# A change to a kernel

A Trainium2 kernel in Tile. Each change is traced through the code before it is run; then its result is given, and at the end why.

## The kernel

This version passes the check below.

~~~python
import math
from contextlib import ExitStack
import concourse.bass as bass
import concourse.tile as tile
from concourse import mybir
from concourse._compat import with_exitstack
from concourse.masks import make_identity
F32 = mybir.dt.float32
F32R = mybir.dt.float32r
AF = mybir.ActivationFunctionType
ALU = mybir.AluOpType
AX = mybir.AxisListType
P = 128
HD = 16
HP = 32
KS = 4 * HD
HG = 4
EPS_LN = 1e-5
EPS = 1e-6
Q_B = 128.0
ROPE_BASE = 10000.0
TWO_PI_HI = 6.28125
TWO_PI_LO = 2.0 * math.pi - 6.28125
ROUND = 1.5 * 2.0**23
SIN_MAX = 3.1415925
@with_exitstack
def xattn_ffn(
    ctx: ExitStack,
    tc: tile.TileContext,
    x: bass.AP,
    ctxT: bass.AP,
    pos: bass.AP,
    wq: bass.AP,
    wkv: bass.AP,
    wout: bass.AP,
    bout: bass.AP,
    wfcT: bass.AP,
    wprojT: bass.AP,
    out: bass.AP,
):
    nc = tc.nc
    B, S, D = x.shape
    C = ctxT.shape[1]
    F = wfcT.shape[1]
    NT = S // P
    NTT = B * NT
    KD, KC, KF = D // P, C // P, F // P
    NH = D // HD
    NG = NH // HG
    NS = 4
    NU = NT * HG // 2
    LEAD = 12
    NES = 4
    VS = HD + 1
    FB = F // 512
    PSUM = bass.MemoryType.PSUM
    const = ctx.enter_context(tc.tile_pool(name="const", bufs=1))
    big = ctx.enter_context(tc.tile_pool(name="big", bufs=1))
    small = ctx.enter_context(tc.tile_pool(name="small", bufs=4))
    dram = ctx.enter_context(tc.tile_pool(name="dram", bufs=1, space=bass.MemoryType.DRAM))
    x_sb = big.tile([P, NTT, D], F32, name="x_sb")
    wq_sb = big.tile([P, KD, D], F32, name="wq_sb", tag="w0")
    wkv_sb = big.tile([P, KC, 2 * D], F32, name="wkv_sb", tag="w1")
    wout_sb = big.tile([P, KD, D], F32, name="wout_sb")
    bout_sb = const.tile([P, D], F32, name="bout_sb")
    wfc_d = dram.tile([D, F], F32, name="wfc_d")
    wproj_d = dram.tile([F, D], F32, name="wproj_d")
    q_st = big.tile([P, NS, 2, S], F32R, name="q_st", tag="w2")
    k_st = big.tile([P, NS, 2, S], F32R, name="k_st", tag="w3")
    q_d = [dram.tile([4 * D, S], F32, name=f"q_d{b}") for b in range(B)]
    k_d = [dram.tile([4 * D, S], F32, name=f"k_d{b}") for b in range(B)]
    av_d = [dram.tile([NG * P, S], F32, name=f"av_d{b}") for b in range(B)]
    rden_d = [dram.tile([NH, S], F32, name=f"rden_d{b}") for b in range(B)]
    trig_d = [dram.tile([P, 2, S], F32, name=f"trig_d{b}") for b in range(B)]
    attn = ExitStack()
    apool = attn.enter_context(tc.tile_pool(name="apool", bufs=2))
    ps_s = attn.enter_context(tc.tile_pool(name="ps_s", bufs=3, space=PSUM))
    ps_v = attn.enter_context(tc.tile_pool(name="ps_v", bufs=1, space=PSUM))
    ps_t = attn.enter_context(tc.tile_pool(name="ps_t", bufs=1, space=PSUM))
    ordered = {
        mybir.EngineType.PE,
        mybir.EngineType.DVE,
        mybir.EngineType.Activation,
        mybir.EngineType.SP,
    }
    order = tc.manual_schedule(engines=ordered)
    order.__enter__()
    def load_x(b, t0=0, n=NT):
        nc.sync.dma_start(
            x_sb[:, b * NT + t0 : b * NT + t0 + n, :],
            x[b, t0 * P : (t0 + n) * P, :].rearrange("(t p) d -> p t d", p=P),
        )
    ctx_tiles = {}
    def load_ctx(b):
        ctx_tiles[b] = apool.tile([P, KC, S], F32, name=f"c_sb{b}", tag="c_sb", bufs=1)
        nc.sync.dma_start(ctx_tiles[b], ctxT[b].rearrange("(k p) s -> p k s", p=P))
    def load_columns(dst, w, c0, c1):
        nc.sync.dma_start(dst[:, :, c0:c1], w[:, c0:c1].rearrange("(k p) n -> p k n", p=P))
    def load_pos(b):
        p = apool.tile([P, S], F32, name=f"pos{b}", tag="wch", bufs=3)
        nc.sync.dma_start(
            p, pos[:, b * S : (b + 1) * S].unsqueeze(0).to_broadcast([P // 2, 2, S])
        )
        return p
    posb = [load_pos(0)]
    load_x(0, 0, 2)
    load_x(0, 2, 2)
    load_columns(wq_sb, wq, 0, P)
    load_ctx(0)
    load_columns(wkv_sb, wkv, 0, P)
    load_columns(wq_sb, wq, P, D)
    load_columns(wkv_sb, wkv, P, 2 * D)
    nc.sync.dma_start(bout_sb, bout.to_broadcast([P, D]))
    ident = const.tile([P, P], F32, name="ident")
    make_identity(nc, ident)
    ones = const.tile([P, P], F32, name="ones")
    nc.gpsimd.memset(ones, 1.0)
    mhalf = const.tile([P, NT], F32, name="mhalf")
    nc.gpsimd.memset(mhalf, -0.5)
    col = const.tile([P, 2], F32, name="col")
    for n in range(2):
        row = apool.tile([P, P], F32, name=f"row{n}", tag="avs")
        if n == 0:
            r3 = row.rearrange("p (h i a) -> p h i a", i=4, a=2)
            for i in range(4):
                nc.gpsimd.memset(r3[:, :, i, :], ROPE_BASE ** (-i / 4.0))
        else:
            r3 = row.rearrange("p (h j r) -> p h j r", j=2, r=HD // 2)
            for j in range(2):
                nc.gpsimd.memset(r3[:, :, j, :], 2.0 * j - 1.0)
        nc.vector.tensor_tensor(row, row, ident, ALU.mult)
        nc.vector.tensor_reduce(col[:, n : n + 1], row, AX.X, ALU.add)
    mparts = []
    for i in range(2):
        mp = apool.tile([P, NT, P], F32, name=f"mparts{i}", tag=f"mparts{i}", bufs=1)
        nc.gpsimd.memset(mp, 0.0)
        mparts.append(mp)
    sel_col = const.tile([P, 2], F32, name="sel_col")
    nc.vector.tensor_reduce(
        sel_col,
        ident.rearrange("p (h c) -> p h c", h=2)[:, :, 0:4].rearrange(
            "p h (l r) -> p r h l", r=2
        ),
        AX.XY,
        ALU.add,
    )
    sel = const.tile([P, 2, P], F32R, name="sel")
    for r in range(2):
        nc.vector.tensor_scalar(sel[:, r, :], ones, sel_col[:, r : r + 1], None, ALU.mult)
    VW = NH * VS + HD
    va = []
    for i in range(2):
        va_i = apool.tile([P, NT, VW], F32, name=f"va{i}", tag=f"va{i}", bufs=1)
        nc.gpsimd.memset(va_i, 1.0)
        va.append(va_i)
    def rstd(var, scale, eps, n, name):
        r = small.tile([P, n], F32, name=name, tag=f"rstd{n}")
        nc.gpsimd.tensor_scalar(r, var, scale, eps, ALU.mult, ALU.add)
        nc.gpsimd.tensor_tensor(r, r, mhalf[:, :n], ALU.pow)
        return r
    trig = big.tile([P, 2, 2, S], F32, name="trig", tag="w5")
    def trig_table(b, pb, e):
        ang = apool.tile([P, 2, S], F32, name=f"ang{b}", tag="es", bufs=NES)
        e.tensor_scalar(ang[:, 0, :], pb, col[:, 0:1], math.pi / 2, ALU.mult, ALU.add)
        e.tensor_scalar(ang[:, 1, :], pb, col[:, 0:1], col[:, 1:2], ALU.mult, ALU.mult)
        for n in range(2):
            a = ang[:, n, :]
            turns = apool.tile([P, S], F32, name=f"turns{b}_{n}", tag="avs")
            e.tensor_scalar(turns, a, 0.5 / math.pi, ROUND, ALU.mult, ALU.add)
            e.tensor_scalar(turns, turns, ROUND, None, ALU.subtract)
            for part in (TWO_PI_HI, TWO_PI_LO):
                if e is nc.vector:
                    e.scalar_tensor_tensor(a, turns, -part, a, ALU.mult, ALU.add)
                else:
                    turn = apool.tile([P, S], F32, name=f"turn{b}_{n}_{part}", tag="low", bufs=1)
                    e.tensor_scalar(turn, turns, part, None, ALU.mult)
                    e.tensor_tensor(a, a, turn, ALU.subtract)
            e.tensor_scalar(a, a, SIN_MAX, -SIN_MAX, ALU.min, ALU.max)
        return ang
    def trig_sin(b, ang):
        if b == 0:
            nc.scalar.activation(trig[:, 0, :, :], ang, AF.Sin)
        else:
            nc.scalar.activation(ang, ang, AF.Sin)
            nc.sync.dma_start(trig_d[b], ang)
    def load_trig(b):
        nc.sync.dma_start(trig[:, b % 2, :, :], trig_d[b])
    prologue = [True]
    later = {}
    def put_off(s, f):
        later.setdefault(s, []).append(f)
    def bank(name):
        if prologue[0]:
            return ps_s.tile([P, 2, S], F32, name=name, tag="s")[:, 0, :]
        return ps_t.tile([P, S], F32, name=name, tag="t")
    norms = {}
    def norm1(b, t):
        if t == 0:
            norms[b] = [small.tile([P, NT, 2], F32, name=f"mv1_{b}", tag="mv1")]
        mv = norms[b][0]
        st = small.tile([P, 6], F32, name=f"st1_{b}_{t}", tag="st1")
        nc.vector.bn_stats(st, x_sb[:, b * NT + t, :])
        nc.vector.bn_aggr(mv[:, t, :], st)
        if t == NT - 1:
            norms[b].append(rstd(mv[:, :, 1], 1.0, EPS_LN, NT, f"r1_{b}"))
    xh, xT = {}, {}
    def normed(b, t):
        tt = b * NT + t
        mv, r = norms[b]
        xh[b, t] = apool.tile([P, D], F32, name=f"xh{tt}", tag="xh")
        nc.vector.tensor_scalar(
            xh[b, t], x_sb[:, tt, :], mv[:, t, 0:1], r[:, t : t + 1], ALU.subtract, ALU.mult
        )
        nc.gpsimd.tensor_tensor(x_sb[:, tt, :], x_sb[:, tt, :], bout_sb, ALU.add)
    def tokens(b, t, s):
        if t == 0:
            xT[b] = big.tile([P, KD, S], F32, name=f"xT{b}", tag="w4")
        tp = bank(f"xtp{b}_{t}")
        for k in range(KD):
            nc.tensor.transpose(
                tp[:, k * P : (k + 1) * P], xh[b, t][:, k * P : (k + 1) * P], ident
            )
        put_off(
            s + 1,
            lambda: nc.scalar.copy(
                xT[b][:, :, t * P : (t + 1) * P], tp.rearrange("p (k n) -> p k n", k=KD)
            ),
        )
    SWAP = [(p // HD) * HD + (p + HD // 2) % HD for p in range(32)]
    def heads(b, n, what, s):
        name = f"{what}{b}_{n}"
        p = bank(f"{what}p{b}_{n}")
        src, w, kk = (xT[b], wq_sb, KD) if what == "q" else (ctx_tiles[b], wkv_sb, KC)
        for k in range(kk):
            nc.tensor.matmul(
                p, w[:, k, n * P : (n + 1) * P], src[:, k, :], start=k == 0, stop=k == kk - 1
            )
        e = nc.vector if prologue[0] else nc.gpsimd
        rot = apool.tile([P, S], F32, name=f"rot_{name}", tag="rot")
        oth = apool.tile([P, S], F32, name=f"oth_{name}", tag="oth")
        high = apool.tile([P, S], F32R, name=f"sh_{name}", tag="sh")
        low = apool.tile([P, S], F32, name=f"sl_{name}", tag="sl")
        dst = (q_d if what == "q" else k_d)[b][n * 4 * P : (n + 1) * 4 * P, :]
        rows = dst.rearrange("(p k) s -> k p s", k=4)
        def turn():
            nc.scalar.copy(rot, p)
            nc.vector.stream_shuffle(oth, p, SWAP)
            e.tensor_tensor(oth, oth, trig[:, b % 2, 1, :], ALU.mult)
            e.tensor_tensor(rot, rot, trig[:, b % 2, 0, :], ALU.mult)
            e.tensor_tensor(rot, rot, oth, ALU.add)
        def split():
            nc.scalar.copy(high, rot)
            e.tensor_tensor(low, rot, high.bitcast(F32), ALU.subtract)
        def store(part, blocks):
            for i in blocks:
                nc.sync.dma_start(rows[i], part)
        hs, ls = ((0, 2), (1, 3)) if what == "q" else ((0, 1), (2, 3))
        put_off(s + 1, turn)
        put_off(s + 4, split)
        put_off(s + 5, lambda: store(high.bitcast(F32), hs))
        put_off(s + 6, lambda: store(low, ls))
    def values(b, t, s):
        p = bank(f"vp{b}_{t}")
        for k in range(KC):
            nc.tensor.matmul(
                p,
                ctx_tiles[b][:, k, t * P : (t + 1) * P],
                wkv_sb[:, k, D : 2 * D],
                start=k == 0,
                stop=k == KC - 1,
            )
        put_off(
            s + 1,
            lambda: nc.scalar.copy(
                va[b % 2][:, t, 0 : NH * VS].rearrange("p (h d) -> p h d", d=VS)[:, :, 0:HD],
                p.rearrange("p (h d) -> p h d", d=HD),
            ),
        )
    def load_stacks(i):
        b, g = divmod(i, NG)
        r0 = g * HG * KS
        for st, d in ((k_st, k_d), (q_st, q_d)):
            nc.sync.dma_start(
                st[:, i % NS, :, :].bitcast(F32),
                d[b][r0 : r0 + HG * KS, :].rearrange("(r p) s -> p r s", p=P),
            )
    half_rows = [slice(h * KS, (h + 1) * KS) for h in range(2)]
    mx = {}
    mrows = {}
    def logits(i, u):
        t, r = divmod(u, 2)
        lp = ps_s.tile([P, 2, S], F32, name=f"lp{i}_{u}", tag="s")
        for h, rows in enumerate(half_rows):
            nc.tensor.matmul(
                lp[:, h, :],
                q_st[rows, i % NS, r, t * P : (t + 1) * P],
                k_st[rows, i % NS, r, :],
                start=True,
                stop=True,
            )
        return lp
    def maxima(i, u, lp):
        t, r = divmod(u, 2)
        if u == 0:
            mx[i] = small.tile([P, NT, 2, 2], F32, name=f"mx{i}", tag="mx")
        nc.vector.tensor_reduce(mx[i][:, t, :, r], lp, AX.X, ALU.max, negate=True)
        if u == NU - 1:
            mp = mparts[i % 2].rearrange("p t (h c) -> p t h c", h=2)
            high = mp[:, :, :, 0:2]
            nc.vector.tensor_copy(high.bitcast(F32R), mx[i])
            nc.vector.tensor_tensor(
                mp[:, :, :, 2:4].bitcast(F32R), mx[i], high, ALU.subtract
            )
    def place_maxima(i, s):
        tp = bank(f"mtp{i}")
        for t in range(NT):
            nc.tensor.transpose(tp[:, t * P : (t + 1) * P], mparts[i % 2][:, t, :], ident)
        def post():
            mrows[i] = apool.tile([P, S], F32R, name=f"mrows{i}", tag="mrows")
            nc.scalar.copy(mrows[i], tp)
        put_off(s + 1, post)
    def exponentials(i, u):
        c, r = divmod(u, 2)
        sp = ps_s.tile([P, 2, S], F32, name=f"sp{i}_{u}", tag="s")
        for h, rows in enumerate(half_rows):
            nc.tensor.matmul(
                sp[:, h, :],
                k_st[rows, i % NS, r, c * P : (c + 1) * P],
                q_st[rows, i % NS, r, :],
                start=True,
                stop=False,
            )
        for h, rows in enumerate(half_rows):
            nc.tensor.matmul(
                sp[:, h, :], sel[rows, r, :], mrows[i][rows, :], start=False, stop=True
            )
        es = apool.tile([P, 2, S], F32, name=f"es{i}_{u}", tag="es", bufs=NES)
        nc.scalar.activation(es, sp, AF.Exp, scale=1.0 / math.sqrt(HD))
        return es
    def weigh(i, c, es, av):
        b, g = divmod(i, NG)
        for r in range(2):
            for h in range(2):
                j = 2 * r + h
                v0 = (g * HG + j) * VS
                nc.tensor.matmul(
                    av[j * HP : (j + 1) * HP, :],
                    va[b % 2][:, c, v0 : v0 + HP],
                    es[r][:, h, :],
                    start=c == 0,
                    stop=c == NT - 1,
                )
    aT = {}
    def attended(i, av, s):
        b, g = divmod(i, NG)
        n = g // 2
        avs = apool.tile([P, S], F32, name=f"avs{i}", tag="avs")
        nc.scalar.copy(avs, av)
        nc.sync.dma_start(av_d[b][g * P : (g + 1) * P, :], avs)
        if g == 0:
            aT[b] = big.tile([P, KD, S], F32, name=f"aT{b}", tag="aT", bufs=2)
        if g % 2 == 0:
            return
        rows = av_d[b][n * 2 * P : (n + 1) * 2 * P, :].rearrange("(h r) s -> h r s", r=HP)
        W = 2 * HG * S // P
        den = small.tile([P, W], F32, name=f"den{i}", tag="den", bufs=2)
        rec = rden_d[b][n * 2 * HG : (n + 1) * 2 * HG, :]
        def fetch():
            nc.sync.dma_start(den, rows[:, HD, :].rearrange("h (q w) -> h q w", w=W))
            nc.sync.dma_start(aT[b][:, n, :], rows[:, 0:HD, :])
        def invert():
            nc.vector.reciprocal(den, den)
            nc.sync.dma_start(rec.rearrange("h (q w) -> (h q) w", w=W), den)
        def spread():
            rb = big.tile([P, S], F32, name=f"rb{i}", tag="rb")
            nc.sync.dma_start(rb, rec.unsqueeze(1).to_broadcast([2 * HG, HD, S]))
            nc.gpsimd.tensor_tensor(aT[b][:, n, :], aT[b][:, n, :], rb, ALU.mult)
        put_off(s + 2, fetch)
        put_off(s + 5, invert)
        put_off(s + 7, spread)
    def projected(b, t, p):
        for k in range(KD):
            nc.tensor.matmul(
                p,
                aT[b][:, k, t * P : (t + 1) * P],
                wout_sb[:, k, :],
                start=k == 0,
                stop=k == KD - 1,
            )
        tt = b * NT + t
        return lambda: nc.vector.tensor_tensor(x_sb[:, tt, :], p, x_sb[:, tt, :], ALU.add)
    NW = F // P
    wsums = const.tile([P, 2 * NW], F32, name="wsums")
    gam_fc = const.tile([P, 3], F32, name="gam_fc")
    gam_pr = const.tile([P, 3], F32, name="gam_pr")
    def chunk(c):
        if c < NW:
            k, n = divmod(c, FB)
            rows, cols = slice(k * P, (k + 1) * P), slice(n * 512, (n + 1) * 512)
            return wfcT[rows, cols], wfc_d[rows, cols], gam_fc
        rows = slice((c - NW) * P, (c - NW + 1) * P)
        return wprojT[rows, :], wproj_d[rows, :], gam_pr
    def sum_chunk(c, s):
        w = apool.tile([P, D], F32, name=f"wm{c}", tag="wch", bufs=3)
        nc.sync.dma_start(w, chunk(c)[0])
        put_off(
            s + 6,
            lambda: nc.vector.tensor_reduce(
                wsums[:, c : c + 1], w, AX.X, ALU.add, apply_absolute_value=True
            ),
        )
    def sign_chunk(c, s):
        w = apool.tile([P, D], F32, name=f"ws{c}", tag="wch", bufs=3)
        src, dst, gam = chunk(c)
        nc.sync.dma_start(w, src)
        low = apool.tile([P, D], F32, name=f"low{c}", tag="low", bufs=1)
        nc.gpsimd.tensor_scalar(low, w, gam[:, 2:3], None, ALU.is_lt)
        nc.gpsimd.tensor_scalar(w, w, gam[:, 1:2], None, ALU.is_gt)
        nc.gpsimd.tensor_tensor(w, w, low, ALU.subtract)
        put_off(s + 6, lambda: nc.sync.dma_start(dst, w))
    def mean_abs(layer, gam, s):
        total = small.tile([P, 1], F32, name=f"total{layer}", tag="total")
        nc.vector.tensor_reduce(
            total, wsums[:, layer * NW : (layer + 1) * NW], AX.X, ALU.add
        )
        gp = bank(f"gp{layer}")
        nc.tensor.matmul(gp[:, 0:1], ones, total, start=True, stop=True)
        def post():
            nc.vector.tensor_scalar(gam[:, 0:1], gp[:, 0:1], 1.0 / (F * D), None, ALU.mult)
            nc.vector.tensor_scalar(gam[:, 1:2], gam[:, 0:1], EPS, 0.5, ALU.add, ALU.mult)
            nc.vector.tensor_scalar(gam[:, 2:3], gam[:, 1:2], -1.0, None, ALU.mult)
        put_off(s + 1, post)
    n_groups = B * NG
    def run(s):
        for f in later.pop(s, []):
            f()
    for t in range(NT):
        norm1(0, t)
    for b in range(1, B):
        posb.append(load_pos(b))
    trig_sin(0, trig_table(0, posb[0], nc.vector))
    normed(0, 0)
    normed(0, 1)
    s0 = -1000
    steps = [
        lambda s: heads(0, 0, "k", s),
        lambda s: tokens(0, 0, s),
        lambda s: tokens(0, 1, s),
        lambda s: tokens(0, 2, s),
        lambda s: tokens(0, 3, s),
        None,
        lambda s: heads(0, 0, "q", s),
        lambda s: values(0, 0, s),
        lambda s: values(0, 1, s),
        lambda s: heads(0, 1, "k", s),
        lambda s: values(0, 2, s),
        lambda s: values(0, 3, s),
        lambda s: heads(0, 1, "q", s),
    ]
    for n, step in enumerate(steps):
        run(s0)
        if step:
            step(s0)
        if n in (1, 2):
            normed(0, n + 1)
        s0 += 1
    angs = [trig_table(b, posb[b], nc.vector if b < 3 else nc.gpsimd) for b in range(1, B)]
    for n in range(4):
        run(s0)
        s0 += 1
    load_stacks(0)
    load_x(1)
    for n in range(4):
        run(s0)
        s0 += 1
    assert not later
    for i in range(1, 4):
        load_stacks(i)
    nc.sync.dma_start(wout_sb, wout.rearrange("(k p) n -> p k n", p=P))
    lps = {}
    for n in range(LEAD + 2):
        if n < LEAD:
            lps[n] = logits(*divmod(n, NU))
        if n > 0 and n - 1 < LEAD:
            maxima(*divmod(n - 1, NU), lps.pop(n - 1))
        if n == NU + 1:
            place_maxima(0, 0)
            run(1)
    for b in range(1, B):
        trig_sin(b, angs[b - 1])
    prologue[0] = False
    av, es = {}, {}
    for s in range(n_groups * NU + 3):
        i, u = divmod(s, NU)
        b, g = divmod(i, NG)
        on = i < n_groups
        run(s)
        if u == 2 and i > 0:
            attended(i - 1, av.pop(i - 1), s)
        if on:
            if u == 3 and 4 <= i + 3 < n_groups:
                load_stacks(i + 3)
            es[u] = exponentials(i, u)
        ahead = divmod(s + LEAD, NU)
        if ahead[0] < n_groups:
            lp = logits(*ahead)
            maxima(*ahead, lp)
        if on and b + 1 < B:
            if g == 2 and u < NT:
                norm1(b + 1, u)
            if g == 3 and u in (0, 2, 3, 5):
                normed(b + 1, (0, None, 1, 2, None, 3)[u])
        if u % 2:
            j, c = (i, (u - 3) // 2) if u > 1 else (i - 1, NT - 1)
            if 0 <= j < n_groups:
                if c == 0:
                    av[j] = ps_v.tile([P, S], F32, name=f"av{j}", tag="v")
                weigh(j, c, (es[2 * c], es[2 * c + 1]), av[j])
        if not on:
            continue
        if i == 0 and u == 0:
            load_x(2)
        if i == 1 and u == 0:
            load_x(3)
        if g == 3 and u == 0 and b + 1 < B:
            load_trig(b + 1)
            load_ctx(b + 1)
        if u in (2, 6):
            c = 2 * i + u // 4
            if c < 2 * NW:
                sum_chunk(c, s)
            c -= 18
            if 0 <= c < 2 * NW:
                sign_chunk(c, s)
        if u == 5 and i + 1 < n_groups:
            place_maxima(i + 1, s)
        elif u == 6 and i == 8:
            mean_abs(0, gam_fc, s)
        elif u == 6 and i == 16:
            mean_abs(1, gam_pr, s)
        elif g in (0, 2) and u in (0, 2):
            heads(b, 2 + g // 2, "kq"[u // 2], s)
        elif g in (4, 6) and u in (0, 2) and b + 1 < B:
            heads(b + 1, (g - 4) // 2, "kq"[u // 2], s)
        elif g == 3 and u in (1, 3, 4, 6) and b + 1 < B:
            tokens(b + 1, (None, 0, None, 1, 2, None, 3)[u], s)
        elif g in (5, 7) and u in (1, 3) and b + 1 < B:
            values(b + 1, g - 5 + u // 2, s)
        elif b > 0 and (g, u) in ((1, 6), (1, 7), (3, 7), (5, 7)):
            t = ((1, 6), (1, 7), (3, 7), (5, 7)).index((g, u))
            put_off(s + 1, projected(b - 1, t, bank(f"op{b - 1}_{t}")))
        if b == B - 1 and g == 4 and u == 0:
            wfc_sb = []
            for k, tag in enumerate(("w0", "w1", "w4", "w5")):
                wfc_sb.append(big.tile([P, F], F32R, name=f"wfc{k}", tag=tag))
                nc.sync.dma_start(wfc_sb[k].bitcast(F32), wfc_d[k * P : (k + 1) * P, :])
    wproj_sb = []
    for i in range(2):
        w = big.tile([P, KF // 2, D], F32R, name=f"wproj{i}", tag=f"w{2 + i}")
        r0 = i * (F // 2)
        nc.sync.dma_start(
            w.bitcast(F32), wproj_d[r0 : r0 + F // 2, :].rearrange("(k p) n -> p k n", p=P)
        )
        wproj_sb.append(w)
    for s in sorted(later):
        run(s)
    order.__exit__(None, None, None)
    attn.close()
    fpool = ctx.enter_context(tc.tile_pool(name="fpool", bufs=2))
    ps_x = ctx.enter_context(tc.tile_pool(name="ps_x", bufs=2, space=PSUM))
    ps_h = ctx.enter_context(tc.tile_pool(name="ps_h", bufs=4, space=PSUM))
    ps_o = ctx.enter_context(tc.tile_pool(name="ps_o", bufs=2, space=PSUM))
    def center(dst, src, mean):
        nc.vector.tensor_scalar(dst, src, mean, None, ALU.subtract)
    def greatest(x, name):
        size = small.tile([P, 3], F32, name=f"size_{name}", tag="size")
        nc.vector.tensor_reduce(size[:, 0:1], x, AX.X, ALU.max, apply_absolute_value=True)
        for i, sign in ((1, 1.0), (2, -1.0)):
            nc.vector.tensor_scalar(
                size[:, i : i + 1], size[:, 0:1], sign * (Q_B - EPS) / Q_B, None, ALU.mult
            )
        return size
    def clip(x, size):
        nc.vector.tensor_scalar(x, x, size[:, 1:2], size[:, 2:3], ALU.min, ALU.max)
    def factor(var, scale, eps, gam, name):
        r = rstd(var, scale, eps, 1, f"r_{name}")
        f = small.tile([P, 1], F32, name=f"f_{name}", tag=f"f_{name[0]}")
        nc.gpsimd.tensor_tensor(f, r, gam[:, 0:1], ALU.mult)
        return f
    def high_part(tp, name, tag):
        high = fpool.tile([P, 4, P], F32R, name=f"{tag}h_{name}", tag=f"{tag}h")
        nc.scalar.copy(high, tp)
        return high
    def low_part(tp, high, name, tag):
        low = fpool.tile([P, 4, P], F32R, name=f"{tag}l_{name}", tag=f"{tag}l")
        nc.vector.tensor_tensor(low, tp, high.bitcast(F32), ALU.subtract)
        return low
    def transposed(src, name):
        tp = ps_x.tile([P, 4, P], F32, name=f"tp_{name}", tag="x")
        for k in range(4):
            nc.tensor.transpose(tp[:, k, :], src[:, k * P : (k + 1) * P], ident)
        return tp
    mv1, f1, dtp, dT = {}, {}, {}, {}
    h, st3, mv2, f2, size2, ftp, fT, op = {}, {}, {}, {}, {}, {}, {}, {}
    def stats(i):
        st = small.tile([P, 6], F32, name=f"st2_{i}", tag="st2")
        mv1[i] = small.tile([P, 2], F32, name=f"mv2_{i}", tag="mv2")
        nc.vector.bn_stats(st, x_sb[:, i, :])
        nc.vector.bn_aggr(mv1[i], st)
        f1[i] = factor(mv1[i][:, 1:2], 1.0 + EPS, EPS * EPS_LN, gam_fc, f"a{i}")
    def prepare(i):
        d = fpool.tile([P, D], F32, name=f"d{i}", tag="d")
        center(d, x_sb[:, i, :], mv1[i][:, 0:1])
        clip(d, greatest(d, f"a{i}"))
        return d
    def first_T(i, d):
        tp = transposed(d, f"d{i}")
        high = high_part(tp, f"{i}", "dT")
        dT[i] = (high, low_part(tp, high, f"{i}", "dT"))
    def first(i, n):
        if n == 0:
            h[i] = fpool.tile([P, F], F32, name=f"h{i}", tag="h", bufs=3)
            st3[i] = small.tile([P, FB, 6], F32, name=f"st3_{i}", tag="st3")
        cols = slice(n * 512, (n + 1) * 512)
        hp = ps_h.tile([P, 512], F32, name=f"hp{i}_{n}", tag="h")
        for half in range(2):
            for k in range(KD):
                nc.tensor.matmul(
                    hp,
                    dT[i][half][:, k, :],
                    wfc_sb[k][:, cols],
                    start=half == 0 and k == 0,
                    stop=half == 1 and k == KD - 1,
                )
        nc.scalar.activation(h[i][:, cols], hp, AF.Gelu, scale=f1[i])
    def first_stats(i, n):
        nc.vector.bn_stats(st3[i][:, n, :], h[i][:, n * 512 : (n + 1) * 512])
        if n == FB - 1:
            mv2[i] = small.tile([P, 2], F32, name=f"mv3_{i}", tag="mv3")
            nc.vector.bn_aggr(mv2[i], st3[i].rearrange("p n s -> p (n s)"))
            f2[i] = factor(mv2[i][:, 1:2], 1.0, EPS, gam_pr, f"b{i}")
    def second_T(i, n):
        ftp[i, n] = transposed(h[i][:, n * 512 : (n + 1) * 512], f"f{i}_{n}")
        fT[i, n] = high_part(ftp[i, n], f"{i}_{n}", "fT")
    def second_low(i, n):
        fT[i, n] = (fT[i, n], low_part(ftp[i, n], fT[i, n], f"{i}_{n}", "fT"))
    def second(i, n):
        if n == 0:
            op[i] = ps_o.tile([P, D], F32, name=f"fp{i}", tag="o")
        for half in range(2):
            for k in range(4):
                kk = 4 * n + k
                nc.tensor.matmul(
                    op[i],
                    fT[i, n][half][:, k, :],
                    wproj_sb[kk // (KF // 2)][:, kk % (KF // 2), :],
                    start=half == 0 and kk == 0,
                    stop=half == 1 and kk == KF - 1,
                )
    def finish(i):
        b, t = divmod(i, NT)
        o = fpool.tile([P, D], F32, name=f"o{i}", tag="o")
        nc.vector.scalar_tensor_tensor(o, op[i], f2[i], x_sb[:, i, :], ALU.mult, ALU.add)
        nc.sync.dma_start(out[b, t * P : (t + 1) * P, :], o)
    ordered = {mybir.EngineType.PE, mybir.EngineType.DVE, mybir.EngineType.Activation}
    with tc.manual_schedule(engines=ordered):
        stats(0)
        stats(1)
        first_T(0, prepare(0))
        for i in range(NTT + 2):
            a, m, z = i < NTT, 1 <= i <= NTT, i >= 2
            if z:
                second_T(i - 2, 0)
            if m:
                first_stats(i - 1, FB - 1)
            if z:
                second_low(i - 2, 0)
            if a:
                first(i, 0)
            if z:
                second_T(i - 2, 1)
            if m:
                center(h[i - 1], h[i - 1], mv2[i - 1][:, 0:1])
            if a:
                first_stats(i, 0)
            if z:
                second_low(i - 2, 1)
                second(i - 2, 0)
            if a:
                first(i, 1)
            if m:
                size2[i - 1] = greatest(h[i - 1], f"b{i - 1}")
            if z:
                second_T(i - 2, 2)
            if a:
                first_stats(i, 1)
            if z:
                second_low(i - 2, 2)
            if m:
                clip(h[i - 1], size2[i - 1])
            if z:
                second(i - 2, 1)
            if a:
                first(i, 2)
            if i + 1 < NTT:
                d = prepare(i + 1)
            if z:
                second_T(i - 2, 3)
            if a:
                first_stats(i, 2)
            if z:
                second_low(i - 2, 3)
                second(i - 2, 2)
            if i + 1 < NTT:
                first_T(i + 1, d)
            if i + 2 < NTT:
                stats(i + 2)
            if a:
                first(i, 3)
            if i == 1:
                for t in range(NT):
                    p = ps_o.tile([P, D], F32, name=f"op{B - 1}_{t}", tag="o")
                    projected(B - 1, t, p)()
            if z:
                second(i - 2, 3)
                finish(i - 2)
def kernel(
    x,
    ctx_1024,
    fside_BxSx2_0,
    L0_xattn_Wq,
    L0_xattn_Wkv,
    L0_xattn_Wout,
    L0_xattn_bout,
    L0_ffn_w_fc,
    L0_ffn_w_proj,
):
    import numpy as np
    import concourse.bacc as bacc
    from concourse.bass_utils import run_bass_kernel_spmd
    D = np.shape(x)[-1]
    def by_pair(w):
        w = np.asarray(w)
        w = w.reshape(w.shape[0], D // HD, 2, 4, 2).transpose(0, 1, 4, 3, 2)
        return w.reshape(w.shape[0], D)
    wkv = np.asarray(L0_xattn_Wkv)
    arrays = {
        "x": np.asarray(x),
        "ctxT": np.asarray(ctx_1024).transpose(0, 2, 1),
        "pos": np.asarray(fside_BxSx2_0).reshape(-1, 2).T,
        "wq": by_pair(L0_xattn_Wq),
        "wkv": np.concatenate([by_pair(wkv[:, :D]), wkv[:, D:]], axis=1),
        "wout": np.asarray(L0_xattn_Wout),
        "bout": np.asarray(L0_xattn_bout).reshape(1, D),
        "wfcT": np.asarray(L0_ffn_w_fc).T,
        "wprojT": np.asarray(L0_ffn_w_proj).T,
    }
    arrays = {f"in_{k}": np.ascontiguousarray(a) for k, a in arrays.items()}
    nc = bacc.Bacc("TRN2", target_bir_lowering=False, num_devices=1)
    args = [
        nc.dram_tensor(k, a.shape, mybir.dt.from_np(a.dtype), kind="ExternalInput").ap()
        for k, a in arrays.items()
    ]
    args.append(nc.dram_tensor("out", np.shape(x), F32, kind="ExternalOutput").ap())
    with tile.TileContext(nc) as tc:
        xattn_ffn(tc, *args)
    r = run_bass_kernel_spmd(nc, [arrays], core_ids=[0])
    return r.results[0]["out"]
~~~

## The check

Each version is built for the chip and then run in the instruction-level simulator with its race detector on. The run must end, and the outputs must be finite and agree with the reference within bounds. A version can fail by a data race, a semaphore race, a deadlock, NaN or inf, wrong values, a read of memory that it has not written, or a refusal by the build. The simulator fills memory that was never written with NaN and refuses most reads of bytes that still belong to an earlier tile. Tile gives a tile its slot at its first write; tiles of one tag take their slots in the order in which the code first writes them, while other ready work may be reordered; a deadlock over slots is found when the kernel is built.

## Change 1, to the kernel above

~~~diff
--- before.py
+++ after.py
@@ -53,6 +53,7 @@
     NES = 4
     VS = HD + 1
     FB = F // 512
+    UB = 5
     PSUM = bass.MemoryType.PSUM
     const = ctx.enter_context(tc.tile_pool(name="const", bufs=1))
     big = ctx.enter_context(tc.tile_pool(name="big", bufs=1))
@@ -65,8 +66,7 @@
     bout_sb = const.tile([P, D], F32, name="bout_sb")
     wfc_d = dram.tile([D, F], F32, name="wfc_d")
     wproj_d = dram.tile([F, D], F32, name="wproj_d")
-    q_st = big.tile([P, NS, 2, S], F32R, name="q_st", tag="w2")
-    k_st = big.tile([P, NS, 2, S], F32R, name="k_st", tag="w3")
+    q_st, k_st = {}, {}
     q_d = [dram.tile([4 * D, S], F32, name=f"q_d{b}") for b in range(B)]
     k_d = [dram.tile([4 * D, S], F32, name=f"k_d{b}") for b in range(B)]
     av_d = [dram.tile([NG * P, S], F32, name=f"av_d{b}") for b in range(B)]
@@ -150,7 +150,7 @@
     VW = NH * VS + HD
     va = []
     for i in range(2):
-        va_i = apool.tile([P, NT, VW], F32, name=f"va{i}", tag=f"va{i}", bufs=1)
+        va_i = big.tile([P, NT, VW], F32, name=f"va{i}", tag=f"va{i}")
         nc.gpsimd.memset(va_i, 1.0)
         va.append(va_i)
     def rstd(var, scale, eps, n, name):
@@ -279,9 +279,10 @@
     def load_stacks(i):
         b, g = divmod(i, NG)
         r0 = g * HG * KS
-        for st, d in ((k_st, k_d), (q_st, q_d)):
+        for n, st, d in (("k", k_st, k_d), ("q", q_st, q_d)):
+            st[i] = big.tile([P, 2, S], F32R, name=f"{n}_st{i}", tag=f"{n}_st{i % NS}")
             nc.sync.dma_start(
-                st[:, i % NS, :, :].bitcast(F32),
+                st[i].bitcast(F32),
                 d[b][r0 : r0 + HG * KS, :].rearrange("(r p) s -> p r s", p=P),
             )
     half_rows = [slice(h * KS, (h + 1) * KS) for h in range(2)]
@@ -293,8 +294,8 @@
         for h, rows in enumerate(half_rows):
             nc.tensor.matmul(
                 lp[:, h, :],
-                q_st[rows, i % NS, r, t * P : (t + 1) * P],
-                k_st[rows, i % NS, r, :],
+                q_st[i][rows, r, t * P : (t + 1) * P],
+                k_st[i][rows, r, :],
                 start=True,
                 stop=True,
             )
@@ -325,8 +326,8 @@
         for h, rows in enumerate(half_rows):
             nc.tensor.matmul(
                 sp[:, h, :],
-                k_st[rows, i % NS, r, c * P : (c + 1) * P],
-                q_st[rows, i % NS, r, :],
+                k_st[i][rows, r, c * P : (c + 1) * P],
+                q_st[i][rows, r, :],
                 start=True,
                 stop=False,
             )
@@ -430,6 +431,43 @@
             nc.vector.tensor_scalar(gam[:, 1:2], gam[:, 0:1], EPS, 0.5, ALU.add, ALU.mult)
             nc.vector.tensor_scalar(gam[:, 2:3], gam[:, 1:2], -1.0, None, ALU.mult)
         put_off(s + 1, post)
+    wproj_sb = {}
+    def load_second(i):
+        for n in "kq":
+            f = len(wproj_sb)
+            w = big.tile([P, 2, D], F32R, name=f"wproj{f}", tag=f"{n}_st{i % NS}")
+            nc.sync.dma_start(
+                w.bitcast(F32),
+                wproj_d[f * P : (f + 2) * P, :].rearrange("(k p) n -> p k n", p=P),
+            )
+            for k in range(2):
+                wproj_sb[f + k] = w[:, k, :]
+    mv1, f1, dT = {}, {}, {}
+    def stats(i):
+        st = small.tile([P, 6], F32, name=f"st2_{i}", tag="st2")
+        mv1[i] = small.tile([P, 2], F32, name=f"mv2_{i}", tag="mv2")
+        nc.vector.bn_stats(st, x_sb[:, i, :])
+        nc.vector.bn_aggr(mv1[i], st)
+        f1[i] = rstd(mv1[i][:, 1:2], 1.0 + EPS, EPS * EPS_LN, 1, f"r_a{i}")
+    def prepare(i, pool, tag):
+        d = pool.tile([P, D], F32, name=f"d{i}", tag=tag)
+        nc.vector.tensor_scalar(
+            d, x_sb[:, i, :], mv1[i][:, 0:1], f1[i], ALU.subtract, ALU.mult
+        )
+        return d
+    def first_T(i, d, bank):
+        b, t = divmod(i, NT)
+        if t == 0:
+            dT[b] = (
+                big.tile([P, KD, S], F32R, name=f"dTh{b}", tag="aT", bufs=2),
+                big.tile([P, KD, S], F32R, name=f"dTl{b}", tag=f"va{b % 2}"),
+            )
+        tp = bank(f"tp_d{i}")
+        for k in range(KD):
+            nc.tensor.transpose(tp[:, k, :], d[:, k * P : (k + 1) * P], ident)
+        high, low = (x[:, :, t * P : (t + 1) * P] for x in dT[b])
+        nc.scalar.copy(high, tp)
+        nc.vector.tensor_tensor(low, tp, high.bitcast(F32), ALU.subtract)
     n_groups = B * NG
     def run(s):
         for f in later.pop(s, []):
@@ -549,181 +587,193 @@
         elif b > 0 and (g, u) in ((1, 6), (1, 7), (3, 7), (5, 7)):
             t = ((1, 6), (1, 7), (3, 7), (5, 7)).index((g, u))
             put_off(s + 1, projected(b - 1, t, bank(f"op{b - 1}_{t}")))
+        if b == B - 1 and g >= NG - NS and u == NU - 1:
+            load_second(i)
         if b == B - 1 and g == 4 and u == 0:
             wfc_sb = []
             for k, tag in enumerate(("w0", "w1", "w4", "w5")):
                 wfc_sb.append(big.tile([P, F], F32R, name=f"wfc{k}", tag=tag))
                 nc.sync.dma_start(wfc_sb[k].bitcast(F32), wfc_d[k * P : (k + 1) * P, :])
-    wproj_sb = []
-    for i in range(2):
-        w = big.tile([P, KF // 2, D], F32R, name=f"wproj{i}", tag=f"w{2 + i}")
-        r0 = i * (F // 2)
-        nc.sync.dma_start(
-            w.bitcast(F32), wproj_d[r0 : r0 + F // 2, :].rearrange("(k p) n -> p k n", p=P)
-        )
-        wproj_sb.append(w)
     for s in sorted(later):
         run(s)
+    for t in range(NT):
+        stats(t)
+    for t in range(NT):
+        first_T(t, prepare(t, apool, "xh"), lambda name: ps_t.tile([P, KD, P], F32, name=name, tag="t"))
     order.__exit__(None, None, None)
     attn.close()
     fpool = ctx.enter_context(tc.tile_pool(name="fpool", bufs=2))
-    ps_x = ctx.enter_context(tc.tile_pool(name="ps_x", bufs=2, space=PSUM))
-    ps_h = ctx.enter_context(tc.tile_pool(name="ps_h", bufs=4, space=PSUM))
-    ps_o = ctx.enter_context(tc.tile_pool(name="ps_o", bufs=2, space=PSUM))
-    def center(dst, src, mean):
-        nc.vector.tensor_scalar(dst, src, mean, None, ALU.subtract)
-    def greatest(x, name):
-        size = small.tile([P, 3], F32, name=f"size_{name}", tag="size")
-        nc.vector.tensor_reduce(size[:, 0:1], x, AX.X, ALU.max, apply_absolute_value=True)
-        for i, sign in ((1, 1.0), (2, -1.0)):
-            nc.vector.tensor_scalar(
-                size[:, i : i + 1], size[:, 0:1], sign * (Q_B - EPS) / Q_B, None, ALU.mult
-            )
-        return size
-    def clip(x, size):
-        nc.vector.tensor_scalar(x, x, size[:, 1:2], size[:, 2:3], ALU.min, ALU.max)
-    def factor(var, scale, eps, gam, name):
-        r = rstd(var, scale, eps, 1, f"r_{name}")
-        f = small.tile([P, 1], F32, name=f"f_{name}", tag=f"f_{name[0]}")
-        nc.gpsimd.tensor_tensor(f, r, gam[:, 0:1], ALU.mult)
-        return f
-    def high_part(tp, name, tag):
-        high = fpool.tile([P, 4, P], F32R, name=f"{tag}h_{name}", tag=f"{tag}h")
-        nc.scalar.copy(high, tp)
-        return high
-    def low_part(tp, high, name, tag):
-        low = fpool.tile([P, 4, P], F32R, name=f"{tag}l_{name}", tag=f"{tag}l")
-        nc.vector.tensor_tensor(low, tp, high.bitcast(F32), ALU.subtract)
-        return low
-    def transposed(src, name):
-        tp = ps_x.tile([P, 4, P], F32, name=f"tp_{name}", tag="x")
-        for k in range(4):
-            nc.tensor.transpose(tp[:, k, :], src[:, k * P : (k + 1) * P], ident)
-        return tp
-    mv1, f1, dtp, dT = {}, {}, {}, {}
-    h, st3, mv2, f2, size2, ftp, fT, op = {}, {}, {}, {}, {}, {}, {}, {}
-    def stats(i):
-        st = small.tile([P, 6], F32, name=f"st2_{i}", tag="st2")
-        mv1[i] = small.tile([P, 2], F32, name=f"mv2_{i}", tag="mv2")
-        nc.vector.bn_stats(st, x_sb[:, i, :])
-        nc.vector.bn_aggr(mv1[i], st)
-        f1[i] = factor(mv1[i][:, 1:2], 1.0 + EPS, EPS * EPS_LN, gam_fc, f"a{i}")
-    def prepare(i):
-        d = fpool.tile([P, D], F32, name=f"d{i}", tag="d")
-        center(d, x_sb[:, i, :], mv1[i][:, 0:1])
-        clip(d, greatest(d, f"a{i}"))
-        return d
-    def first_T(i, d):
-        tp = transposed(d, f"d{i}")
-        high = high_part(tp, f"{i}", "dT")
-        dT[i] = (high, low_part(tp, high, f"{i}", "dT"))
-    def first(i, n):
-        if n == 0:
-            h[i] = fpool.tile([P, F], F32, name=f"h{i}", tag="h", bufs=3)
-            st3[i] = small.tile([P, FB, 6], F32, name=f"st3_{i}", tag="st3")
-        cols = slice(n * 512, (n + 1) * 512)
-        hp = ps_h.tile([P, 512], F32, name=f"hp{i}_{n}", tag="h")
-        for half in range(2):
-            for k in range(KD):
+    ps_h = ctx.enter_context(tc.tile_pool(name="ps_h", bufs=2, space=PSUM))
+    ps_o = ctx.enter_context(tc.tile_pool(name="ps_o", bufs=1, space=PSUM))
+    ps_x = ctx.enter_context(tc.tile_pool(name="ps_x", bufs=1, space=PSUM))
+    ps_m = ctx.enter_context(tc.tile_pool(name="ps_m", bufs=1, space=PSUM))
+    mean_w = fpool.tile([P, P], F32, name="mean_w", bufs=1)
+    nc.gpsimd.memset(mean_w, 1.0 / P)
+    ones_r = fpool.tile([P, P], F32R, name="ones_r", bufs=1)
+    wsum = fpool.tile([P, D], F32, name="wsum", bufs=1)
+    hid, rel, parts, shift, acc, fin, outs, opre = {}, {}, {}, {}, {}, {}, {}, {}
+    def xbank(name):
+        return ps_x.tile([P, KD, P], F32, name=name, tag="x")
+    def first(b, f):
+        hp = ps_h.tile([P, S], F32, name=f"hp{b}_{f}", tag="h")
+        for k in range(KD):
+            for half in range(2):
                 nc.tensor.matmul(
                     hp,
-                    dT[i][half][:, k, :],
-                    wfc_sb[k][:, cols],
+                    wfc_sb[k][:, f * P : (f + 1) * P],
+                    dT[b][half][:, k, :],
                     start=half == 0 and k == 0,
                     stop=half == 1 and k == KD - 1,
                 )
-        nc.scalar.activation(h[i][:, cols], hp, AF.Gelu, scale=f1[i])
-    def first_stats(i, n):
-        nc.vector.bn_stats(st3[i][:, n, :], h[i][:, n * 512 : (n + 1) * 512])
-        if n == FB - 1:
-            mv2[i] = small.tile([P, 2], F32, name=f"mv3_{i}", tag="mv3")
-            nc.vector.bn_aggr(mv2[i], st3[i].rearrange("p n s -> p (n s)"))
-            f2[i] = factor(mv2[i][:, 1:2], 1.0, EPS, gam_pr, f"b{i}")
-    def second_T(i, n):
-        ftp[i, n] = transposed(h[i][:, n * 512 : (n + 1) * 512], f"f{i}_{n}")
-        fT[i, n] = high_part(ftp[i, n], f"{i}_{n}", "fT")
-    def second_low(i, n):
-        fT[i, n] = (fT[i, n], low_part(ftp[i, n], fT[i, n], f"{i}_{n}", "fT"))
-    def second(i, n):
-        if n == 0:
-            op[i] = ps_o.tile([P, D], F32, name=f"fp{i}", tag="o")
+        hid[b, f] = fpool.tile([P, S], F32, name=f"h{b}_{f}", tag="h", bufs=3)
+        nc.scalar.activation(hid[b, f], hp, AF.Gelu, scale=gam_fc[:, 0:1])
+    def shifted(b):
+        p = ps_m.tile([P, S], F32, name=f"sp{b}", tag="m")
+        nc.tensor.matmul(p, mean_w, hid[b, 0], start=True, stop=True)
+        shift[b] = fpool.tile([P, S], F32, name=f"shift{b}", tag="shift", bufs=1)
+        nc.scalar.copy(shift[b], p)
+    def relative(b, f):
+        u = fpool.tile([P, S], F32, name=f"u{b}_{f}", tag="u", bufs=3)
+        nc.vector.tensor_tensor(u, hid.pop((b, f)), shift[b], ALU.subtract)
+        high = fpool.tile([P, S], F32R, name=f"uh{b}_{f}", tag="uh", bufs=UB)
+        nc.scalar.copy(high, u)
+        sq = fpool.tile([P, S], F32, name=f"sq{b}_{f}", tag="sq")
+        nc.scalar.activation(sq, u, AF.Square)
+        if f == 0:
+            acc[b] = [
+                fpool.tile([P, S], F32, name=f"acc{n}{b}", tag=f"acc{n}") for n in range(2)
+            ]
+            nc.gpsimd.memset(acc[b][0], 0.0)
+            nc.gpsimd.memset(acc[b][1], 0.0)
+        nc.gpsimd.tensor_tensor(acc[b][1], acc[b][1], sq, ALU.add)
+        rel[b, f] = (u, high)
+    def low_part(b, f):
+        u, high = rel.pop((b, f))
+        low = fpool.tile([P, S], F32R, name=f"ul{b}_{f}", tag="ul", bufs=UB)
+        nc.vector.tensor_tensor(low, u, high.bitcast(F32), ALU.subtract)
+        nc.vector.tensor_tensor(acc[b][0], acc[b][0], u, ALU.add)
+        parts[b, f] = (high, low)
+    def second(b, f, t):
+        if f == 0 and t == 0:
+            outs[b] = [
+                ps_o.tile([P, D], F32, name=f"fp{b}_{i}", tag=f"o{i}") for i in range(NT)
+            ]
         for half in range(2):
-            for k in range(4):
-                kk = 4 * n + k
+            nc.tensor.matmul(
+                outs[b][t],
+                parts[b, f][half][:, t * P : (t + 1) * P],
+                wproj_sb[f],
+                start=half == 0 and f == 0,
+                stop=half == 1 and f == KF - 1,
+            )
+    def column_sums():
+        p = ps_m.tile([P, D], F32, name="wsp", tag="m")
+        for f in range(KF):
+            nc.tensor.matmul(p, ones_r, wproj_sb[f], start=f == 0, stop=f == KF - 1)
+        nc.scalar.copy(wsum, p)
+    def totals(b):
+        p = ps_m.tile([P, 2, NT], F32, name=f"tot{b}", tag="m")
+        for n in range(2):
+            for t in range(NT):
                 nc.tensor.matmul(
-                    op[i],
-                    fT[i, n][half][:, k, :],
-                    wproj_sb[kk // (KF // 2)][:, kk % (KF // 2), :],
-                    start=half == 0 and kk == 0,
-                    stop=half == 1 and kk == KF - 1,
+                    p[:, n, t : t + 1],
+                    acc[b][n][:, t * P : (t + 1) * P],
+                    ones[:, 0:1],
+                    start=True,
+                    stop=True,
                 )
-    def finish(i):
-        b, t = divmod(i, NT)
-        o = fpool.tile([P, D], F32, name=f"o{i}", tag="o")
-        nc.vector.scalar_tensor_tensor(o, op[i], f2[i], x_sb[:, i, :], ALU.mult, ALU.add)
+        m = small.tile([P, 3, NT], F32, name=f"m{b}", tag="m")
+        nc.vector.tensor_scalar(m[:, 0, :], p[:, 0, :], -1.0 / F, None, ALU.mult)
+        nc.vector.tensor_scalar(m[:, 1, :], p[:, 1, :], 1.0 / F, None, ALU.mult)
+        nc.gpsimd.tensor_tensor(m[:, 2, :], m[:, 0, :], m[:, 0, :], ALU.mult)
+        nc.gpsimd.tensor_tensor(m[:, 1, :], m[:, 1, :], m[:, 2, :], ALU.subtract)
+        r = rstd(m[:, 1, :], 1.0, EPS, NT, f"r_b{b}")
+        nc.gpsimd.tensor_tensor(r, r, gam4, ALU.mult)
+        fin[b] = (m, r)
+    def centered(b, t):
+        o = fpool.tile([P, D], F32, name=f"o{b}_{t}", tag="o", bufs=3)
+        nc.vector.scalar_tensor_tensor(
+            o, wsum, fin[b][0][:, 0, t : t + 1], outs[b][t], ALU.mult, ALU.add
+        )
+        opre[b, t] = o
+    def finish(b, t):
+        o = opre.pop((b, t))
+        nc.vector.scalar_tensor_tensor(
+            o, o, fin[b][1][:, t : t + 1], x_sb[:, b * NT + t, :], ALU.mult, ALU.add
+        )
         nc.sync.dma_start(out[b, t * P : (t + 1) * P, :], o)
     ordered = {mybir.EngineType.PE, mybir.EngineType.DVE, mybir.EngineType.Activation}
     with tc.manual_schedule(engines=ordered):
-        stats(0)
-        stats(1)
-        first_T(0, prepare(0))
-        for i in range(NTT + 2):
-            a, m, z = i < NTT, 1 <= i <= NTT, i >= 2
-            if z:
-                second_T(i - 2, 0)
-            if m:
-                first_stats(i - 1, FB - 1)
-            if z:
-                second_low(i - 2, 0)
-            if a:
-                first(i, 0)
-            if z:
-                second_T(i - 2, 1)
-            if m:
-                center(h[i - 1], h[i - 1], mv2[i - 1][:, 0:1])
-            if a:
-                first_stats(i, 0)
-            if z:
-                second_low(i - 2, 1)
-                second(i - 2, 0)
-            if a:
-                first(i, 1)
-            if m:
-                size2[i - 1] = greatest(h[i - 1], f"b{i - 1}")
-            if z:
-                second_T(i - 2, 2)
-            if a:
-                first_stats(i, 1)
-            if z:
-                second_low(i - 2, 2)
-            if m:
-                clip(h[i - 1], size2[i - 1])
-            if z:
-                second(i - 2, 1)
-            if a:
-                first(i, 2)
-            if i + 1 < NTT:
-                d = prepare(i + 1)
-            if z:
-                second_T(i - 2, 3)
-            if a:
-                first_stats(i, 2)
-            if z:
-                second_low(i - 2, 3)
-                second(i - 2, 2)
-            if i + 1 < NTT:
-                first_T(i + 1, d)
-            if i + 2 < NTT:
-                stats(i + 2)
-            if a:
-                first(i, 3)
-            if i == 1:
+        nc.vector.tensor_copy(ones_r, ones)
+        gam4 = small.tile([P, NT], F32, name="gam4", tag="gam4")
+        nc.gpsimd.tensor_scalar(gam4, ones[:, 0:NT], gam_pr[:, 0:1], None, ALU.mult)
+        steps = [(b, f) for b in range(B) for f in range(KF)]
+        todo = list(steps)
+        after = {}
+        ds = {}
+        hold = 0
+        def behind(n, f):
+            after.setdefault(n, []).append(f)
+        for n in range(len(steps) + 4):
+            on = n < len(steps)
+            if on:
+                b, f = steps[n]
+                first(b, f)
+                if f == 1:
+                    shifted(b)
+                    relative(b, 0)
+                if f > 0:
+                    relative(b, f)
+                if f == 1:
+                    low_part(b, 0)
+                if f > 0:
+                    low_part(b, f)
+                if f == KF - 1 and on:
+                    behind(n + 1, lambda b=b: totals(b))
+            if on and b == 0 and f < NT:
+                projected(B - 1, f, xbank(f"op{B - 1}_{f}").rearrange("p k n -> p (k n)"))()
+            if on and b + 1 < B and 2 <= f < 2 + 3 * NT:
+                t, m = divmod(f - 2, 3)
+                i = (b + 1) * NT + t
+                if m == 0:
+                    stats(i)
+                elif m == 1:
+                    ds[i] = prepare(i, fpool, "d")
+            if on and b + 1 < B and f >= 5 and f % 3 == 2:
+                i = (b + 1) * NT + f // 3 - 1
+                first_T(i, ds.pop(i), xbank)
+            if n == 7:
+                column_sums()
+            count = 0
+            while todo and count < 2 and n >= hold:
+                sb, sf = todo[0]
+                m = sb * KF + sf
+                if on and n - m < (3 if sf == 0 else 2):
+                    break
+                if sb == B - 1 and sf >= KF - 2:
+                    break
+                todo.pop(0)
+                count += 1
                 for t in range(NT):
-                    p = ps_o.tile([P, D], F32, name=f"op{B - 1}_{t}", tag="o")
-                    projected(B - 1, t, p)()
-            if z:
-                second(i - 2, 3)
-                finish(i - 2)
+                    second(sb, sf, t)
+                if sf == KF - 1:
+                    hold = n + 3
+                    for t in range(NT):
+                        behind(n, lambda b=sb, t=t: centered(b, t))
+                        behind(n + 1 + t, lambda b=sb, t=t: finish(b, t))
+                    break
+            for x in after.pop(n, []):
+                x()
+            if not on and len(todo) == 2:
+                break
+        for n in sorted(after):
+            for x in after[n]:
+                x()
+        for t in range(NT):
+            for sb, sf in todo:
+                second(sb, sf, t)
+            centered(B - 1, t)
+            finish(B - 1, t)
 def kernel(
     x,
     ctx_1024,
~~~

### Trace

1. The diff in order, with B=4, S=512, D=512, F=2048 (the code's loops need NT=4, NG=8, FB=4).
- `UB = 5` is added.
- `q_st`/`k_st` become dicts of per-group tiles on eight tags `k_st0..3`, `q_st0..3`, each 4096 B.
- `va` moves from `apool` to `big`.
- `load_stacks`, `logits` and `exponentials` are re-indexed.
- `load_second`, `stats`, `prepare` and `first_T` are added, using tags `xh`, `aT` and `va{b%2}`.
- The wproj load moves into the attention loop, and batch 0's transposes go on `ps_t`.
- The second phase is rewritten in transposed form. PSUM: `ps_h` 2, `ps_o` 4 tags of 1, `ps_x` 1, `ps_m` 1. SBUF tags: h, shift, u, uh, ul, sq, acc0, acc1, o, d.
- A new driver uses `todo`, `after`, `hold`, then a tail.

2. Stack slots. Is group i's slot still being read when it is replaced? `load_stacks(i + 3)` runs at u=3 of group i and takes tag (i+3)%4, that of group i-1, whose last `exponentials(i-1, 7)` is traced earlier. Group 31 is loaded at i=28. `logits` runs 12 units ahead, so it first reads group i+3 at group i+1, u=4, after its load. Ordered.

3. `load_second`. It runs at i=28..31, u=7, after `exponentials(i, 7)`, the last reader of that stack. Each call makes two tiles of two chunks, and 4*2*2 = 16 = KF. `f = len(wproj_sb)` gives 0, 2, ..., 14, with rows f*128 to (f+2)*128, and `w[:, k, :]` is [128, 512]. The last `sign_chunk` is c=31 at i=24, u=6; its store runs six steps later, before i=28. The SP queue waits here on PE work that needs no later SP work. No cycle here.

4. Reused `aT` and `va` slots. aT0..aT3 alternate over two slots. `dTh0` needs aT2's, whose last `projected(2, 3)` is in batch 3. `dTl0` takes `va0`, last read by group 23; 8192 B fits beside 8960 B. `dTh1` takes aT3's slot: `projected(B - 1, f)` is traced at f=0..3 and `first_T(4)` at f=5. `dTl1` takes `va1`, idle after group 31. Later batches replace tiles two batches old, or for `dTl`, those of the same parity. All readers precede.

5. Space. PSUM is 2+4+1+1 = 8 banks. In phase one the stacks remain 32768 B and `va` only changes pool. Is the new phase two larger than that passing peak? `fpool`: 512+512+2048 for the constants, h 6144, shift 2048, u 6144, uh 10240, ul 10240, sq 4096, acc 8192, o 6144, d 4096, which sum to 60416 B. With `va` 17920 that is 78336 B. Phase one's `apool` with `va` is 75264 B plus `c_sb` at 2048*KC. C is not printed as a number, but KC of at least 2 gives 79360 B or more. The bound holds for KC of 2 and up; `small` loses more tags than it gains.

6. Arithmetic. `shift` is the mean of chunk 0 over partitions, per token. The output is (u@w - mean(u)*wsum)*rstd*gam plus the residual, and subtracting a per-token shift cancels. Variance is E[u²]-E[u]². The removed clip changed values by a factor of about 1e-6/128. `totals` writes separate columns of one bank with `start=True`; by the Trainium skill's PSUM page this clears written-bits, not data, and nothing there accumulates later. Values look right.

7. Operands of phase two. `first` multiplies F32R by F32R, [128,128] by [128,512], into one bank. `second` uses F32R on both sides. `totals` uses F32 on both. GpSimd touches only SBUF. `column_sums` at n=7 precedes every `centered`. Nothing illegal is visible.

8. Feeding of dT. For the next batch, `stats` runs at f=2,5,8,11, `prepare` at 3,6,9,12 and `first_T` at 5,8,11,14, with i offsets 0,1,2,3. Tag d has two slots and at most one is pending. Complete before f=0 of the next batch.

9. Does `UB = 5` suffice at the batch turn? `second` of m=15 needs n-15 >= 2, so n=17, and then `hold = 20`. By n=20 the parts live before any `second` are m=16, 17, 18, 19, 20: five. Exactly full. Two units are then consumed per step, so the count falls. Tag u holds at most two or three, and h at most two.

10. The output banks at that turn. At n=17 the four `centered(0, t)` are traced, and batch 1's `second` first writes `o0..o3` at n=20. PE's write follows DVE's earlier read. Orderly, provided that every `centered` can run.

11. Can they? `behind(n, lambda ...: centered(b, t))` is queued four times for the same n=17, while `behind(n + 1 + t, ... finish(b, t))` puts the finishes at n=18, 19, 20, 21. `after.pop(17)` therefore traces `centered(0,0)`, `(0,1)`, `(0,2)`, `(0,3)` consecutively. Each makes `fpool.tile(..., tag="o", bufs=3)` and writes it on VectorE.

12. Slots of tag o: the first three writes take 0, 1 and 2. The fourth needs `o0_0` released. Its accessors are `finish(0, 0)`, a VectorE `scalar_tensor_tensor` in place on o, and the output DMA after it. Could `finish(0, 0)` move ahead? `ordered` contains `EngineType.DVE`, and `manual_schedule(engines=ordered)` fixes VectorE to code order, so `finish(0, 0)` stands behind `centered(0, 3)`. `centered(0, 3)` waits for a slot that only a later instruction of its own queue can free. No earlier tile helps: batch 0 is the first user, and all four are live at once in `opre`. The cycle is closed.

13. The tail. For batch 3, `centered(B - 1, t)` and `finish(B - 1, t)` alternate, so one or two o tiles suffice. The fault belongs to batches 0, 1 and 2.

14. Weighing. Steps 2 to 10 show no earlier refusal, unwritten read or unordered access. The four-live, three-slot cycle on tag o does not depend on timing, and it should be found over slots while the kernel is built. The forecast is a deadlock.

Verdict before the run: it deadlocks (chance of passing: 4 in 100).

### Result

The version deadlocked.

~~~text
DeadlockException: Deadlock detected!
Tile acc03_7474 (needed by I-7476, InstMemset from kernel.py::646) is waiting for a slot of tag 'acc0' of pool 'fpool' (bufs=2); all of that tag's slots are held by acc01_6322, acc02_6898.
Tile acc13_7475 (needed by I-7477, InstMemset from kernel.py::647) is waiting for a slot of tag 'acc1' of pool 'fpool' (bufs=2); all of that tag's slots are held by acc11_6323, acc12_6899.
Tile o0_3_6354 (needed by I-6355, InstTensorScalarPtr from kernel.py::695) is waiting for a slot of tag 'o' of pool 'fpool' (bufs=3); all of that tag's slots are held by o0_0_6348, o0_1_6350, o0_2_6352.
Tile fp1_3_6435 (needed by I-6442, InstMatmult from kernel.py::662) is waiting for a slot of tag 'o3' of pool 'ps_o' (bufs=1); all of that tag's slots are held by fp0_3_5824.
If the tiles on a line above must be live at the same time, raise bufs= for their tag or give some of them another tag.
  line 815, in kernel: with tile.TileContext(nc) as tc:
~~~

## Trying a fix

Steps 11 and 12 found it: o0_3 (I-6355) waits on o0_0, o0_1 and o0_2, all of tag o's three slots. The fp1_3, acc03 and acc13 lines follow from stalled VectorE. Four tiles must live together, so tag o needs four slots.

~~~diff
--- before.py
+++ after.py
@@ -692,5 +692,5 @@
         fin[b] = (m, r)
     def centered(b, t):
-        o = fpool.tile([P, D], F32, name=f"o{b}_{t}", tag="o", bufs=3)
+        o = fpool.tile([P, D], F32, name=f"o{b}_{t}", tag="o", bufs=4)
         nc.vector.scalar_tensor_tensor(
             o, wsum, fin[b][0][:, 0, t : t + 1], outs[b][t], ALU.mult, ALU.add
~~~

All four centered writes of a batch now have slots, so fp0_3 is released and the finishes follow; the next batch's four come after those finishes. The pool grows by 2048 B to 62464 B, or 80384 B with va, within phase one's space if KC is at least 3. Tags uh and ul remain exactly full at five. Values past the stall are untested, the main remaining risk. Chance of passing: 83 in 100.

The patched version passed the check.

The run confirms that four slots of `tag="o"` end the deadlock and that no other fault stops the check; the patched version was not run on a chip. The patch cures the fault and gives up none of the change, at 2048 B more per partition. Emitting each `finish` right after its `centered`, as the tail does, is another place to mend. The forecast's `KC` rests on an unprinted value, and it says so.

## Why change 1 failed

On an engine held to code order, a tag needs as many slots as it has tiles that are, at one point of that order, already written and still waiting for a later instruction of that engine. The rule follows from `manual_schedule` and from a slot being free only after its tile's last use.

Before the change, `finish` wrote its tile once and only the output DMA read it. No later VectorE instruction had to run before that slot came free.

On a chip. The build stops while the instructions are being ordered, so no program exists and nothing reaches a chip.

The trace in hindsight. The forecast was right, and by the true cause. Step 12 decided it, from step 11's count of four `centered` at n=17 against finishes at n=18 to 21.

Recounted, these hold: five parts live at n=20 against `UB = 5`, 60416 B for `fpool`, 75264 B for `apool` with `va` before `c_sb`, and 8 PSUM banks.

The patched version's pass settles, for the check, the doubts on space, stack reuse, `UB`, operands and values in steps 2 to 10. Step 5's comparison rested on an unprinted C, bounded by assuming KC of at least 2; the added slot raises that bound to 3.

To carry over. When an engine in `manual_schedule` writes several tiles of one tag whose slots come free only after later instructions of that engine, count in code order the most tiles that wait at once and compare that with the tag's `bufs`.
